# A change to a kernel

A Trainium2 kernel in raw Bass. Each change is traced through the code before it is run; then its result is given, and at the end why.

## The inputs

The reference program's inputs, by name, type and shape:

~~~text
x: float32 [6250, 512]
src: int32 [100000]
dst: int32 [100000]
L0_gnn_t_emb: float32 [256]
L0_gnn_W: float32 [512, 512]
L0_gnn_b: float32 [512]
L0_gnn_Wt: float32 [256, 512]
L0_gnn_bt: float32 [512]
L1_gnn_Wl1: float32 [512, 512]
L1_gnn_Wr1: float32 [512, 512]
L1_gnn_b1: float32 [512]
L1_gnn_Wl2: float32 [512, 512]
L1_gnn_Wr2: float32 [512, 512]
L1_gnn_b2: float32 [512]
~~~

## The kernel

This version passes the check below. Parts that the changes do not touch are left out, as marked.

~~~python
import concourse.bass as bass
from concourse import mybir
from contextlib import ExitStack
def gnn_resnorm(nc, x, src, dst, t_emb, w0, b0, wt, bt, wl1t, wr1t, b1, wl2t, wr2t, b2, out):
    fp32, bf16 = mybir.dt.float32, mybir.dt.bfloat16
    i32, i16 = mybir.dt.int32, mybir.dt.int16
    ALU, ACT = mybir.AluOpType, mybir.ActivationFunctionType
    N, D = x.shape
    E = src.shape[0]
    P = 128
    T = -(-N // P)
    TAIL = N - (T - 1) * P
# ... lines 13 to 15 left out
    H = P // 2
    WT = 2 * T
    WIN_BITS = 127
    assert WT + 1 <= WIN_BITS
    CH = 2
    GROUP = CH * P
    SLOTS = 8
    HR = 4
    FRONT = SLOTS * GROUP
    REAL = -(-(FRONT + E) // GROUP)
    NBLK = -(-REAL // SLOTS)
# ... lines 27 to 29 left out
    NC = NG * CH
# ... lines 31 to 68 left out
    GMAX = DW * (-(-CCOLS // CB) + 1)
    TWOS = [(t, min(2, T // 7 - t % (T // 7))) for t in range(T) if t % (T // 7) % 2 == 0]
    PAIRS = len(TWOS) // 7
    assert len(TWOS) == 7 * PAIRS
    HB = 34
    EPAD = NG * GROUP
    NB, BT = 7, T // 7
    assert EC % HB == 0 and NB * BT == T and EC // HB % 2 == 1
    assert CQ * QC == NC and CQ <= P and EPAD > FRONT + P * EC
    ctx = ExitStack()
    with ctx:
        def sb(name, shape, dt, scope=ctx):
            return scope.enter_context(nc.sbuf_tensor(name, shape, dt))
        def pb(name, shape, dt):
            return ctx.enter_context(nc.psum_tensor(name, shape, dt))
        def sem(name):
            return ctx.enter_context(nc.semaphore(name))
        src_rows = nc.dram_tensor("src_rows", [NG, GROUP], i32, kind="Internal").ap()
        dst_rows = nc.dram_tensor("dst_rows", [NG, GROUP], i32, kind="Internal").ap()
        table0 = nc.dram_tensor("table0", [T * P, D], fp32, kind="Internal").ap()
        rows32 = [nc.dram_tensor(f"rows32_{n}", [T * P, D], fp32, kind="Internal").ap() for n in range(1, NL)]
        tables = [table0] + rows32
# ... lines 91 to 101 stand in the diff
        ones = sb("ones", [P, P], fp32)
        ident = sb("ident", [P, P], fp32)
        iota_row = sb("iota_row", [P, P], bf16)
        iota_key = sb("iota_key", [P, KEYS], bf16)
        zeros = sb("zeros", [P, P], bf16)
        dinv = sb("dinv", [P, T], fp32)
        rcnt = sb("rcnt", [P, T], fp32)
        sums = sb("sums", [P, T], fp32)
        root = sb("root", [P, T], fp32)
        sqsum = sb("sqsum", [P, T], fp32)
        eps = sb("eps", [P, 1], fp32)
        unsorted = sb("unsorted", [1, 8], i32)
        start_blk = sb("start_blk", [1, 1], i32)
        counts = sb("counts", [P, CTILES, P], i16)
        cbuf = sb("cbuf", [P, P], fp32)
        lifted = sb("lifted", [P, 1], fp32)
        dense_first = sb("dense_first", [1, DW + 1], i32)
        dense_shift = sb("dense_shift", [1, DW + 1], i32)
        dense_seq = sb("dense_seq", [1, 2 * (DW + 1)], i32)
        key_base = sb("key_base", [P, DW + 1], fp32)
        idx_ring = sb("idx_ring", [P, 2 * SLOTS * CH], i32)
        early = ExitStack()
        dst_nat = sb("dst_nat", [P, EC], i32, early)
        dst_next = sb("dst_next", [P, EC], i32, early)
        late_ext = sb("late_ext", [P, EC], i32, early)
        dst_ext = sb("dst_ext", [P, EC], i32, early)
        dst_hi_i = sb("dst_hi_i", [P, EC], i32, early)
        dst_lo_i = sb("dst_lo_i", [P, EC], i32, early)
# ... lines 130 to 136 left out
        hpad = sb("hpad", [1, EPAD - E - FRONT], i32, early)
# ... lines 138 to 141 left out
        assert 4 * NC <= 4 * SLOTS * CH * H
# ... lines 143 to 146 left out
        end_w = sb("end_w", [P, WX], fp32, mid)
        grp_f = sb("grp_f", [P, 2, WX], fp32, mid)
        grp_i = sb("grp_i", [P, WT], i32, mid)
        grp_s = sb("grp_s", [P, WT], i32, mid)
        end_g = sb("end_g", [P, WT], fp32, mid)
        first_i = sb("first_i", [P, 2], i32, mid)
        first_f = sb("first_f", [P, 3], fp32, mid)
        iota_w = sb("iota_w", [P, WX], fp32, mid)
        iota_s = sb("iota_s", [P, SB], fp32, mid)
        pick = sb("pick", [P, SB + 2, WT], fp32, mid)
        ended_s = sb("ended_s", [P, SB], fp32, mid)
        ended_h = sb("ended_h", [P, 1], fp32, mid)
        ended_t = sb("ended_t", [P, 1], fp32, mid)
        rooted_w = sb("rooted_w", [P, 2], fp32, mid)
        rooted_f = sb("rooted_f", [P, 2], fp32, mid)
        rooted_i = sb("rooted_i", [P, 1], i32, mid)
        half_last = sb("half_last", [P, 1], fp32, mid)
        node_mask = sb("node_mask", [P, DW + 1], fp32, mid)
        dense_f = sb("dense_f", [1, 7, DW + 1], fp32, mid)
# ... lines 166 to 172 stand in the diff
        key = sb("key", [P, CCOLS], fp32, dense)
        oh_key = sb("oh_key", [P, BATCHES * KEYS, CB], bf16, dense)
        dense.close()
        W_right = sb("W_right", [P, KD, D], fp32)
        W = (W_left, W_right)
        agg = sb("agg", [P, D], fp32)
        aggT = sb("aggT", [P, D], fp32)
        half_sum = sb("half_sum", [H, D], fp32)
        sort = ExitStack()
        sort_gap = sb("sort_gap", [P, SORT_GAP], fp32, sort)
        sort_src = sb("sort_src", [P, EC], i32, sort)
        sort_dst = sb("sort_dst", [P, EC], i32, sort)
        sort_tile_i = sb("sort_tile_i", [P, EC], i32, sort)
        sort_tile = sb("sort_tile", [P, EC], fp32, sort)
        sort_skip = sb("sort_skip", [P, EC], fp32, sort)
        before = sb("before", [P, P], fp32, sort)
        not_before = sb("not_before", [P, P], fp32, sort)
        sort_oh = sb("sort_oh", [P, WX], fp32, sort)
        sort_at = sb("sort_at", [P, 2, WX], fp32, sort)
        place = sb("place", [P, 1], fp32, sort)
        place_i = sb("place_i", [P, 1], i32, sort)
        edge_val = sb("edge_val", [P, 2], i32, sort)
# ... lines 195 to 197 left out
        src_nat = sb("src_nat", [P, QC, P], i32, loads)
        drow_nat = sb("drow_nat", [P, QC, P], i32, loads)
# ... lines 200 to 205 left out
        raw = sb("raw", [P, SLOTS, CH, D], fp32)
        columns = ExitStack()
        src_i = sb("src_i", [P, CCOLS], i32, columns)
        part_i = sb("part_i", [P, CCOLS], i32, columns)
# ... lines 210 to 226 left out
        names = """edges_copied pad_made dst_loaded x_loaded consts_made oh_ready oh_used hist_done deg_made
            total_ps rows_loaded rows_cast src_ps dst_ps tabs_made loads_done bias_ps b0_made b0_all_ps bias_made x_biased ended_made
            staged_act staged_dve stage_stored0 stage_stored1 wl_loaded wr_loaded chain oh_made
            self_loaded sum_ready half_taken agg_ready aggT_done aggT_ready prod_ready prod_read next_made next_used
            own_added selfT_done selfT_ready root_ready root_added root_taken
            mean_ready squares_made rstd_ready norm_ready x_stored h_stored h_ready x_reloaded idx_copied
            out_stored start_made ranges_ps ranges_made c_made c_used c_ready c_taken cbuf_ready dense_done last_sum ended_ps ended_copied base_ps rel_made b_loaded end_copied b2_added slot_claimed x_tail_zero""".split()
        names += """order_read order_ps order_known sort_loaded sort_consts sort_oh_made sort_ranked sort_placed
            sort_counted sort_scattered sort_taken sort_read sort_made sort_done""".split()
        S = {n: sem(n) for n in names}
# ... lines 237 to 240 left out
        def tile_of_x(t1):
            return X2[:, bass.ds(t1 * D - D, D)]
        def free_again(n, L, uses):
            return L * (n == SLOTS - 1) + 1 + uses
        def rows_of(t1):
            return bass.ds((t1 % T) * P, P)
        def counts_read(L):
            return (0, OWN0, OWN0 + T + 2)[L]
        def first_block(eng):
            eng.wait_ge(S["start_made"], 1)
            return eng.value_load(start_blk[0:1, 0:1], min_val=0, max_val=B0MAX)
        def each_block(eng, b0, L, part, step=1):
# ... lines 253 to 256 left out
        def dense_bounds(which, table, w):
            return nc.values_load_multi_w_load_instructions(
                table[0:1, bass.ds(w, 2)], engines=[which], min_val=(0 if table is dense_first else -CB * GMAX),
                max_val=GMAX, skip_runtime_bounds_check_because="counts of batches, bounded by the capped number of edges")[1]
# ... lines 261 to 271 left out
        def column(per_node, t1):
            return per_node[:, bass.ds(t1 - 1, 1)]
        def product(L, t1):
            return prod_ps[:, :]
        def hidden(t1):
            return hbuf[:, :, :].rearrange("p b d -> p (b d)")[:, bass.ds((t1 % HID) * D, D)]
        def ended_before(which, g, groups):
            return nc.values_load_multi_w_load_instructions(
                ended[0:1, bass.ds(g, groups + 1)], engines=[which], min_val=0, max_val=WT,
                skip_runtime_bounds_check_because="a count of the windows, made by a sum of as many comparisons")[1]
        def halves_before(which, b):
            return nc.values_load_multi_w_load_instructions(
                halves[0:1, bass.ds(b * (SLOTS // HR), SLOTS // HR + 1)], engines=[which], min_val=0, max_val=WT,
                skip_runtime_bounds_check_because="a count of the windows, made by a sum of as many comparisons")[1]
        def rooted_before(which, b):
            return nc.values_load_multi_w_load_instructions(
                rooted[0:1, bass.ds(b * (SLOTS // HR), SLOTS // HR + 1)], engines=[which], min_val=0, max_val=T,
                skip_runtime_bounds_check_because="held between 0 and T when it is made")[1]
# ... lines 290 to 293 left out
        def batches(eng, first, end, part):
            with eng.If(end > first):
                with eng.Fori(first & BATCH_BITS, end) as g:
                    part(g)
                eng.nop()
        def each(eng, first, end, part, most=WT):
            with eng.If(end > first):
                with eng.Fori(first & WIN_BITS, end) as w:
                    part(nc.s_assert_within(w + 1, 1, most, skip_runtime_bounds_check_because="a window or tile of the graph"))
                eng.nop()
# ... lines 304 to 313 left out
        def _(sp):
# ... lines 315 to 337 left out
            with sp.If(sp.value_load(unsorted[0:1, 0:1], min_val=0, max_val=EPAD) > 0):
# ... lines 339 to 393 left out
            with sp.Fori(0, T - 2) as t:
                t1 = nc.s_assert_within(t + 1, 1, T - 2, skip_runtime_bounds_check_because="the full tiles after the first")
                sp.wait_ge(S["norm_ready"], t1 + T)
                sp.dma_start(out[bass.ds(t1 * P, P), :], tile_of_x(t1)).then_inc(S["out_stored"], 16)
            sp.wait_ge(S["norm_ready"], 2 * T - 1)
            sp.dma_start(out[(T - 1) * P:N, :], X[0:TAIL, T - 2, :]).then_inc(S["out_stored"], 16)
            sp.wait_ge(S["norm_ready"], 2 * T)
            sp.dma_start(out[0:P, :], X[:, T - 1, :]).then_inc(S["out_stored"], 16)
            sp.wait_ge(S["out_stored"], 16 * T)
        @block.gpsimd
        def _(pool):
            nc.gpsimd.memset(hpad[0:1, :], PAD).then_inc(S["pad_made"], 1)
            nc.gpsimd.memset(X[:, T - 2, :], 0.0).then_inc(S["x_tail_zero"], 1)
            nc.gpsimd.memset(lifted[:, :], float(T * P))
            nc.gpsimd.iota(iota_lo[:, :, :], [[1, P], [0, HB]], base=0, channel_multiplier=0,
                           allow_small_or_imprecise_dtypes=True)
            nc.gpsimd.memset(zeros[:, :], 0.0)
            nc.gpsimd.memset(ones[:, :], 1.0)
            nc.gpsimd.memset(ended[0:1, 0:1], 0)
            nc.gpsimd.memset(halves[0:1, 0:1], 0)
            nc.gpsimd.memset(rooted[0:1, 0:1], 0)
# ... lines 415 to 422 stand in the diff
                           allow_small_or_imprecise_dtypes=True).then_inc(S["consts_made"], 1)
            pool.wait_ge(S["consts_made"], 1)
            nc.gpsimd.affine_select(out=lifted[:, :], in_=lifted[:, :], compare_op=ALU.is_ge, fill=0.0, base=-CAP,
                                    pattern=[[0, 1]], channel_multiplier=1)
            nc.gpsimd.affine_select(out=ident[:, :], in_=ident[:, :], compare_op=ALU.not_equal, fill=1.0, base=0,
                                    pattern=[[-1, P]], channel_multiplier=1).then_inc(S["consts_made"], 1)
            pool.wait_ge(S["hist_done"], 1)
            nc.gpsimd.iota(key_base[:, :], [[KEYS, DW + 1]], base=-P * T, channel_multiplier=0,
                           allow_small_or_imprecise_dtypes=True)
            nc.gpsimd.iota(iota_w[:, :], [[1, WX]], base=0, channel_multiplier=0,
                           allow_small_or_imprecise_dtypes=True)
            nc.gpsimd.affine_select(out=node_mask[:, :], in_=ones[:, 0:DW + 1], compare_op=ALU.is_gt, fill=0.0, base=0,
                                    pattern=[[NODE, DW + 1]], channel_multiplier=-1)
            nc.gpsimd.iota(iota_s[:, :], [[P, SB]], base=0, channel_multiplier=1,
                           allow_small_or_imprecise_dtypes=True).then_inc(S["consts_made"], 1)
            pool.wait_ge(S["order_known"], 1)
            with pool.If(pool.value_load(unsorted[0:1, 0:1], min_val=0, max_val=EPAD) > 0):
                pool.wait_ge(S["edges_copied"], 8 * 16)
                nc.gpsimd.affine_select(out=before[:, :], in_=ones[:, :], compare_op=ALU.is_gt, fill=0.0, base=0,
                                        pattern=[[1, P]], channel_multiplier=-1)
                nc.gpsimd.affine_select(out=not_before[:, :], in_=ones[:, :], compare_op=ALU.is_ge, fill=0.0, base=0,
                                        pattern=[[-1, P]], channel_multiplier=1).then_inc(S["sort_consts"], 1)
                last_edge = pool.to_reg(FRONT + E - 1)
                with pool.Fori(0, EC) as c:
                    pool.wait_ge(S["sort_placed"], c + 1)
                    for k, rows in enumerate((src_rows, dst_rows)):
                        pool.sem_inc(S["sort_taken"], 1)
                        nc.gpsimd.indirect_dma_start(
                            out=rows.rearrange("g (e a) -> (g e) a", a=1),
                            out_offset=bass.IndirectOffsetOnAxis(ap=place_i[:, 0:1], axis=0),
# ... lines 453 to 460 left out
            for L in range(NL):
# ... lines 462 to 468 left out
                def gather(i, half):
                    pool.wait_ge(S["idx_copied"], i + 1)
                    for n in range(SLOTS):
                        pool.wait_ge(slot_read[n], i + free_again(n, L, 0))
                        pool.sem_inc(S["slot_claimed"], 1)
                        for j in range(CH):
                            at = (half * SLOTS + n) * CH + j
                            nc.gpsimd.indirect_dma_start(
                                out=raw[:, n, j, :], out_offset=None, in_=tables[L][:, :],
                                in_offset=bass.IndirectOffsetOnAxis(ap=idx_ring[:, at:at + 1], axis=0),
# ... lines 479 to 484 left out
        def _(dve):
# ... lines 486 to 491 left out
            dve.sem_inc(S["prod_read"], PR + LAG)
            dve.sem_inc(S["agg_ready"], 1)
            dve.sem_inc(S["root_added"], 1 + LAG)
            dve.sem_inc(S["x_biased"], LAG)
            dve.sem_inc(S["mean_ready"], LAG)
            dve.sem_inc(S["rstd_ready"], LAG)
            dve.wait_ge(S["dst_loaded"], 16 * 8)
            dve.wait_ge(S["consts_made"], 2)
            link(v.tensor_scalar(late_ext[:, :], dst_nat[:, :], float(P), lifted[:, 0:1], ALU.is_lt, ALU.mult))
            link(v.tensor_tensor(dst_ext[:, :], dst_nat[:, :], late_ext[:, :], ALU.add))
            v.scalar_tensor_tensor(falls[:, :], dst_ext[:, :], 0.0, dst_next[:, :], ALU.add, ALU.is_gt,
# ... lines 503 to 510 left out
            def one_hots(b, half):
                dve.wait_ge(S["oh_used"], b + 1)
                lo_b = dst_lo[:, bass.ds(b * HB, HB)].unsqueeze(1).to_broadcast([P, P, HB])
                hi_b = dst_hi[:, bass.ds(b * HB, HB)].unsqueeze(1).to_broadcast([P, TX, HB])
                v.tensor_tensor(oh_lo[:, half, :, :], iota_lo[:, :, :], lo_b, ALU.is_equal)
                v.tensor_tensor(oh_hi[:, half, :, :], iota_lo[:, 0:TX, :], hi_b,
                                ALU.is_equal).then_inc(S["oh_ready"], 1)
# ... lines 518 to 525 left out
            link(v.tensor_tensor(deg[:, T - 1:T], cnt[:, 0:1], cnt[:, T:TX], ALU.add))
            v.tensor_scalar(dinv[:, :], deg[:, :], 1.0, None, ALU.add).then_inc(S["deg_made"], 1)
# ... lines 528 to 535 left out
            link(v.tensor_tensor_scan(end_w[:, :], ones[:, 0:WX], n_of, 0.0, ALU.mult, ALU.add))
            link(v.tensor_scalar(grp_f[:, 0, :], end_w[:, :], float(FRONT), None, ALU.add))
            v.tensor_scalar(grp_f[:, 1, :], grp_f[:, 0, :], -1.0, None, ALU.add)
# ... lines 539 to 542 left out
            v.tensor_scalar(first_f[:, 0:1], first_i[:, 1:2], float(2 * SLOTS), None, ALU.mult)
            link(v.tensor_scalar(first_f[:, 1:2], first_i[:, 1:2], float(2 * SLOTS // HR), None, ALU.mult))
            dve.wait_ge(S["consts_made"], 3)
            dve.wait_ge(S["order_known"], 1)
            with dve.If(dve.value_load(unsorted[0:1, 0:1], min_val=0, max_val=EPAD) > 0):
                dve.wait_ge(S["sort_loaded"], 32)
                dve.wait_ge(S["sort_consts"], 1)
                v.tensor_scalar(sort_tile_i[:, :], sort_dst[:, :], float(P), lifted[:, 0:1], ALU.is_lt,
                                ALU.mult).then_inc(S["sort_made"], 1)
                dve.wait_ge(S["sort_made"], 1)
                v.tensor_tensor(sort_dst[:, :], sort_dst[:, :], sort_tile_i[:, :], ALU.add).then_inc(S["sort_made"], 1)
# ... lines 554 to 559 left out
                v.tensor_scalar(sort_skip[:, :], sort_tile[:, :], float(WX), float(2 * EPAD), ALU.is_ge,
                                ALU.mult).then_inc(S["sort_done"], 1)
                dve.wait_ge(S["sort_done"], 1)
                with dve.Fori(0, EC) as c:
                    col = bass.ds(c, 1)
                    v.tensor_scalar(sort_oh[:, :], iota_w[:, :], sort_tile[:, col], None,
                                    ALU.is_equal).then_inc(S["sort_oh_made"], 1)
# ... lines 567 to 569 left out
                    v.tensor_tensor(sort_at[:, 0, :], aggT_ps[:, 0:WX], grp_f[:, 0, :],
                                    ALU.add).then_inc(S["sort_read"], 1)
# ... lines 572 to 575 left out
                    v.tensor_tensor(place_i[:, :], place[:, :], sort_skip[:, col],
                                    ALU.add).then_inc(S["sort_read"], 1)
                    dve.wait_ge(S["sort_read"], c * 3 + 3)
                    dve.sem_inc(S["sort_placed"], 1)
                    dve.wait_ge(S["sort_counted"], c + 1)
                    dve.wait_ge(S["sort_scattered"], (c + 1) * 32)
                dve.sem_inc(S["sort_done"], 1)
            dve.nop()
            dve.wait_ge(S["rows_loaded"], 32)
            v.tensor_scalar(drow_f[0:CQ, :, :], drow_nat[0:CQ, :, :], float(-P), None, ALU.add)
            v.tensor_scalar(src_f[0:CQ, :, :], src_nat[0:CQ, :, :], 0.0, float(N - 1), ALU.max,
                            ALU.min).then_inc(S["rows_cast"], 1)
            link(v.tensor_copy(grp_i[:, :], grp_f[:, 1, 2:WX]))
            link(v.tensor_scalar(grp_s[:, :], grp_i[:, :], 8, None, ALU.arith_shift_right))
            v.tensor_scalar(half_last[:, :], iota_s[:, 0:1], float(HR), float(HR - 1), ALU.mult, ALU.add)
            link(v.tensor_tensor(rooted_f[:, 0:1], iota_s[:, 0:1], first_f[:, 1:2], ALU.subtract))
            v.tensor_scalar(rooted_f[:, 1:2], rooted_f[:, 0:1], 0.0, float(T), ALU.is_ge, ALU.mult)
            link(v.tensor_scalar(rooted_f[:, 0:1], rooted_f[:, 0:1], -1.0 / ROUND_HALVES, 1.0 - 1.0 / ROUND_HALVES,
                                 ALU.mult, ALU.add))
            link(v.tensor_scalar(rooted_f[:, 0:1], rooted_f[:, 0:1], 0.0, None, ALU.max))
            link(v.tensor_tensor(rooted_f[:, 0:1], rooted_f[:, 0:1], rooted_f[:, 0:1], ALU.mult))
# ... lines 597 to 603 stand in the diff
            v.tensor_scalar(pick[:, SB, :], end_g[:, :], half_last[:, :], 0.0, ALU.is_le, ALU.add,
                            accum_out=ended_h[:, :])
            link(v.tensor_scalar(pick[:, SB + 1, 0:T], end_g[:, :].rearrange("p (t h) -> p t h", h=2)[:, :, 1],
                                 half_last[:, :], 0.0, ALU.is_le, ALU.add, accum_out=ended_t[:, :]))
            link(v.tensor_tensor(rooted_w[:, 0:1], ended_t[:, :], rooted_w[:, 1:2], ALU.max))
            v.tensor_tensor(rooted_w[:, 0:1], rooted_w[:, 0:1], rooted_f[:, 1:2], ALU.min).then_inc(S["ended_made"], 1)
            def biases():
                dve.wait_ge(S["bias_ps"], 1)
                dve.wait_ge(S["consts_made"], 2)
                v.tensor_copy(bin_row[0:1, :], selfT_ps[0:1, :]).then_inc(S["b0_made"], 1)
            def tile_end_counts():
                dve.wait_ge(S["ended_ps"], 1)
                v.tensor_copy(ended[0:1, 1:1 + NG], hist_ps[0:1, 0:NG])
                v.tensor_copy(rooted[0:1, 1:2 + NW], aggT_ps[0:1, 0:1 + NW])
                v.tensor_copy(halves[0:1, 1:2 + NW], aggT_ps[0:1, P:P + 1 + NW])
                v.tensor_copy(ended_f[0:1, :], hist_ps[0:1, 0:SB * P]).then_inc(S["ended_copied"], 1)
            def column_numbers():
                dve.wait_ge(S["tabs_made"], 2)
                link(v.tensor_copy(iota_ps[:, 0:H], iota_row[:, 0:H]))
            def relative_targets():
                dve.wait_ge(S["tabs_made"], 2)
                dve.wait_ge(S["base_ps"], 1)
                link(v.tensor_copy(dst_tab[:, :], dst_f[:, :]))
                link(v.scalar_tensor_tensor(
                    dst_f[:, CH:NC].rearrange("p (g j) -> p g j", j=CH),
                    hist_ps[:, 0:NG - 1].unsqueeze(2).to_broadcast([P, NG - 1, CH]), -float(H),
                    dst_f[:, CH:NC].rearrange("p (g j) -> p g j", j=CH), ALU.mult, ALU.add))
                v.tensor_scalar(dst_rel[:, 0:NC], dst_f[:, :], -1.0, float(H), ALU.max,
                                ALU.min).then_inc(S["rel_made"], 1)
                dve.wait_ge(S["rel_made"], 1)
            def ranges():
# ... lines 635 to 638 left out
                link(v.tensor_scalar(whole[:, 1:2], whole[:, 0:1], -1.0, 1.0, ALU.mult, ALU.add))
                link(v.tensor_scalar(pos[:, :], dense_rng_ps[0:1, 0:DW + 1], whole[:, 1:2], None, ALU.mult))
                v.tensor_scalar(whole[:, 2:3], end_w[0:1, 1:2], whole[:, 0:1], None, ALU.mult)
                link(v.tensor_scalar(dense_i[:, 0, :], pos[:, :], float(FRONT), None, ALU.add))
                link(v.tensor_scalar(dense_f[0:1, 2, :], pos[:, :], whole[:, 2:3], float(FRONT + P - 1), ALU.add, ALU.add))
# ... lines 644 to 647 left out
                link(v.tensor_scalar(dense_i[:, 0, 0:DW], dense_i[:, 1, 0:DW], CB - 1, None, ALU.add))
# ... lines 649 to 651 left out
                link(v.tensor_tensor_scan(dense_f[0:1, 4, 1:DW + 1], ones[0:1, 0:DW], dense_f[0:1, 3, 0:DW], 0.0, ALU.mult,
                                          ALU.add))
# ... lines 654 to 657 left out
                link(v.scalar_tensor_tensor(dense_f[0:1, 6, 0:DW], dense_f[0:1, 4, 0:DW], float(AHEAD),
                                            dense_f[0:1, 4, 1:DW + 1], ALU.add, ALU.min))
                v.tensor_copy(pairs[:, :, 1], dense_f[0:1, 6, :])
                link(v.tensor_copy(dense_f[0:1, 5, :], dense_i[:, 2, :]))
                v.scalar_tensor_tensor(dense_shift[:, :], dense_f[0:1, 4, :], float(-CB), dense_f[0:1, 5, :], ALU.mult,
                                       ALU.add).then_inc(S["ranges_made"], 1)
# ... lines 664 to 682 left out
            v.tensor_copy(dst_rel[:, NC:NC + SLOTS * CH], dst_rel[:, bass.ds(b0 * (SLOTS * CH), SLOTS * CH)]
                          ).then_inc(S["rel_made"], 1)
            dve.wait_ge(S["rel_made"], 2)
            def dense_columns():
# ... lines 687 to 689 left out
                link(v.scalar_tensor_tensor(key[:, :], dst_tab[:, 0:CCOLS], float(T), key[:, :], ALU.mult, ALU.add))
                link(v.tensor_scalar(part_i[:, :], src_i[:, :], P - 1, None, ALU.bitwise_and))
                link(v.tensor_copy(src_lo[:, :], part_i[:, :]))
            def dense_batch(w, g, shift):
# ... lines 694 to 696 left out
                v.tensor_tensor(oh_src[:, bass.ds((g & (BATCHES - 1)) * P, P), :], iota_row[:, :].unsqueeze(2).to_broadcast([P, P, CB]),
                                src_lo[:, bass.ds(c, CB)].unsqueeze(1).to_broadcast([P, P, CB]), ALU.is_equal)
                v.scalar_tensor_tensor(
                    oh_key[:, bass.ds((g & (BATCHES - 1)) * KEYS, KEYS), :], iota_key[:, :].unsqueeze(2).to_broadcast([P, KEYS, CB]),
                    key_base[:, bass.ds(w, 1)], key[:, bass.ds(c, CB)].unsqueeze(1).to_broadcast([P, KEYS, CB]),
                    ALU.add, ALU.is_equal).then_inc(S["c_made"], 1)
            def count_edges(i, half):
                w = i * 2 + half
                rest, first, ahead = nc.values_load_multi_w_load_instructions(
                    dense_seq[0:1, bass.ds(w * 2 + 1, 3)], engines=[mybir.EngineType.DVE], min_val=0, max_val=GMAX,
# ... lines 707 to 710 left out
            def first_batches():
                ahead = nc.values_load_multi_w_load_instructions(
                    dense_seq[0:1, 0:2], engines=[mybir.EngineType.DVE], min_val=0, max_val=GMAX,
# ... lines 714 to 716 left out
            def own_rows(L, r):
                if L == 1:
                    dve.wait_ge(S["root_ready"], r + (T * (L - 1) + 1))
                    v.tensor_tensor(tile_of_x(r), root_ps[:, :], b_all[:, :],
                                    ALU.add).then_inc(S["root_added"], 1)
                else:
                    v.tensor_tensor(tile_of_x(r), b_all[:, :], tile_of_x(r),
                                    ALU.add).then_inc(S["b2_added"], 1)
                    dve.wait_ge(S["b2_added"], r)
                    dve.wait_ge(S["root_ready"], r + (T * (L - 1) + 1))
                    v.tensor_tensor(tile_of_x(r), root_ps[:, :], tile_of_x(r),
                                    ALU.add).then_inc(S["root_added"], 1)
            def finish(L, t1):
# ... lines 730 to 735 left out
                if L == 1:
                    v.scalar_tensor_tensor(tile_of_x(t1), product(L, t1), scale, tile_of_x(t1), ALU.mult,
                                           ALU.add).then_inc(S["prod_read"], 1)
                    return
                v.scalar_tensor_tensor(tile_of_x(t1), product(L, t1), scale, tile_of_x(t1), ALU.mult, ALU.add,
# ... lines 741 to 744 left out
            def add_halves(L, w1, h):
                if h == 0:
                    dve.wait_ge(S["aggT_done"], tile_at(w1, 0) + T * L)
                if h == 0:
                    dve.wait_ge(S["half_taken"], w1 + WT * L)
                    v.tensor_tensor(agg[0:H, :], sum_ps[0:H, 0:D], half_sum[:, :], ALU.add).then_inc(S["agg_ready"], 1)
                    return
                with dve.If(w1 > WT - 1):
                    dve.wait_ge(S["half_taken"], WT * (L + 1))
                    v.tensor_tensor(agg[H:P, :], sum_ps[0:H, D:2 * D], half_sum[:, :], ALU.add).then_inc(S["last_sum"], 1)
                    dve.wait_ge(S["last_sum"], L + 1)
                    v.tensor_tensor(agg[:, :], dense_ps[:, :], agg[:, :], ALU.add).then_inc(S["agg_ready"], 1)
                with dve.Else():
                    dve.wait_ge(S["half_taken"], w1 + WT * L)
                    v.tensor_tensor(agg[H:P, :], sum_ps[0:H, D:2 * D], half_sum[:, :], ALU.add).then_inc(S["agg_ready"], 1)
                dve.nop()
            def own_part(t1):
                dve.wait_ge(S["agg_ready"], t1 * 2 + 1)
                v.scalar_tensor_tensor(agg[:, :], tile_of_x(t1), column(dinv, t1), agg[:, :], ALU.mult,
                                       ALU.add).then_inc(S["own_added"], 1)
                dve.wait_ge(S["own_added"], t1)
                v.tensor_tensor(tile_of_x(t1), selfT_ps[:, :], tile_of_x(t1), ALU.add).then_inc(S["x_biased"], 1)
            def norm(L, t1):
                ends = L // 2 * T
                dve.wait_ge(S["root_taken"], t1 + (ends + LAG))
                v.reciprocal(column(root, t1), column(root, t1)).then_inc(S["rstd_ready"], 1)
# ... lines 771 to 786 stand in the diff
                        dve.nop()
                        add_halves(L, w1, 0)
                    with dve.Else():
                        if L != 1:
                            with dve.If(w1 > NORM_AT):
                                norm(L, tile_at(w1, NORM_AT))
                            dve.nop()
                        add_halves(L, w1, 1)
                        if L == 0:
                            own_part(tile_at(w1, 0))
                    dve.nop()
                def half_block(which, cols, read, times):
                    dve.wait_ge(read, times)
                    v.tensor_tensor(
                        oh[:, which * HR:(which + 1) * HR, :, :].rearrange("p n j e -> p (n j) e"),
                        iota_ps[:, 0:H].unsqueeze(1).to_broadcast([P, HR * CH, H]),
                        dst_rel[:, cols].unsqueeze(2).to_broadcast([P, HR * CH, H]),
                        ALU.is_equal).then_inc(S["oh_made"], 1)
                def groups(i, b):
                    ends = halves_before(mybir.EngineType.DVE, b)
                    if L > 0:
                        rounds = rooted_before(mybir.EngineType.DVE, b)
                    for half in range(2):
                        if L > 0:
                            each(dve, rounds[half], rounds[half + 1], lambda r: own_rows(L, r), T)
                        else:
                            with dve.If(i < COUNT_BLOCKS):
# ... lines 814 to 823 stand in the diff
                    dve.wait_ge(S["stage_stored1"], 16 * 3 * PAIRS)
                    dense_columns()
                    first_batches()
                if L == 1:
                    dve.wait_ge(S["x_stored"], 16 * T)
                elif L == 2:
                    dve.wait_ge(S["x_reloaded"], 16 * T)
                if L > 0:
                    dve.wait_ge(S["b_loaded"], 16 * L)
                each_block(dve, b0, L, groups)
                if L == 1:
                    finish(L, T - 1)
                    finish(L, T)
                else:
                    norm(L, T - 2)
                    finish(L, T - 1)
                    norm(L, T - 1)
                    finish(L, T)
                    norm(L, T)
        @block.scalar
        def _(act):
            a = nc.scalar
            act.sem_inc(S["h_stored"], 16 * (HID + LAG))
            act.sem_inc(S["aggT_ready"], LAG)
            act.sem_inc(S["c_taken"], 2)
            act.sem_inc(S["squares_made"], LAG)
            act.sem_inc(S["root_taken"], LAG)
# ... lines 851 to 874 left out
            a.activation(idx_tab[:, NC:NC + 2 * SLOTS * CH], idx_tab[:, bass.ds(b0 * (SLOTS * CH), 2 * SLOTS * CH)],
                         ACT.Copy).then_inc(S["tabs_made"], 1)
            act.wait_ge(S["tabs_made"], 3)
            def next_indices(to_half, of_block):
                a.activation(idx_ring[:, bass.ds(to_half * (SLOTS * CH), SLOTS * CH)],
                             idx_tab[:, bass.ds(of_block * (SLOTS * CH), SLOTS * CH)],
                             ACT.Copy).then_inc(S["idx_copied"], 1)
            def next_counts(t1):
                a.activation(cbuf[:, :], counts[:, :, :].rearrange("p t n -> p (t n)")[:, bass.ds(t1 * P - P, P)], ACT.Copy,
# ... lines 884 to 886 left out
            def take_counts(w, of):
                act.wait_ge(S["c_ready"], w + 1)
                of_nodes = of[:, 0:KEYS].rearrange("p (n h) -> p h n", n=NODE)
                a.activation(counts[:, 0:T - 1, bass.ds(w * NODE, NODE)], of_nodes[:, 1:T, :], ACT.Copy)
                a.activation(counts[:, T - 1:T, bass.ds(w * NODE, NODE)], of_nodes[:, 0:1, :],
# ... lines 892 to 911 left out
            def window_end(L, w1):
# ... lines 913 to 923 left out
            def take_sum(L, w1, bank):
                act.wait_ge(S["sum_ready"], w1 + WT * L)
                act.wait_ge(S["agg_ready"], w1 + WT * L)
                a.activation(half_sum[:, :], sum_ps[H:P, bank * D:(bank + 1) * D],
# ... lines 928 to 933 left out
            def deviation(L, t1):
                ends = L // 2 * T
                junk = selfT[:, :] if L == 0 else hbuf[:, 0, :]
                act.wait_ge(S["mean_ready"], t1 + (ends + LAG))
                a.activation(junk, tile_of_x(t1), ACT.Square, bias=column(sums, t1),
                             accum_out=column(sqsum, t1)).then_inc(S["squares_made"], 1)
                act.wait_ge(S["squares_made"], t1 + (ends + LAG))
# ... lines 941 to 946 left out
            for L in range(NL):
# ... lines 948 to 953 left out
                def counts_of_half(i, half):
                    def taken(i):
                        take_counts(i * 2 + half, (root_ps, dense_ps)[half])
                        if half == 1:
# ... lines 958 to 960 left out
                    def ahead(d):
                        if half == 0:
# ... lines 963 to 968 left out
                def groups(i, b):
                    ends = halves_before(mybir.EngineType.Activation, b)
                    if L > 0:
                        rounds = rooted_before(mybir.EngineType.Activation, b)
                    for half in range(2):
                        if L > 0:
                            each(act, rounds[half], rounds[half + 1], lambda r: own_rows(L, r), T)
                        else:
                            counts_of_half(i, half)
                        each(act, ends[half], ends[half + 1], lambda w1: window_end(L, w1))
                    act.wait_ge(slot_full[SLOTS - 1], i * (16 * CH) + 16 * CH)
# ... lines 980 to 993 left out
                    rectify(L, T)
                    take_own(2)
                else:
                    deviation(L, T - 1)
                    deviation(L, T)
                    if L == 0:
                        act.wait_ge(S["dense_done"], OWN0)
                        next_counts(1)
                        take_own(1)
            act.wait_ge(S["self_loaded"], 16 * own_loads(3))
        @block.tensor
        def _(pe):
            mm = nc.tensor.matmul
            def clear(bank, cols):
                return mm(bank[:, 0:cols], zeros[:, :], zeros[:, 0:1].to_broadcast([P, cols]), start=True, stop=False,
                          skip_group_check=True)
            pe.sem_inc(S["oh_used"], 2)
            pe.sem_inc(S["c_used"], BATCHES)
            pe.sem_inc(S["aggT_done"], 1)
# ... lines 1013 to 1019 stand in the diff
            mm(aggT_ps[0:1, 0:1], fall_sum[:, :], ones[:, 0:1], start=True, stop=True).then_inc(S["order_ps"], 1)
            clear(hist_ps, TX)
            def count(b, half):
                pe.wait_ge(S["oh_ready"], b + 1)
                for c in range(HB):
                    last = mm(hist_ps[:, 0:TX], oh_lo[:, half, :, c], oh_hi[:, half, :, c], start=False, stop=False,
                              skip_group_check=True)
                last.then_inc(S["oh_used"], 1)
            with pe.Fori(0, EC // HB - 1, 2) as b:
                count(b, 0)
                count(b + 1, 1)
            count(EC // HB - 1, 0)
            mm(hist_ps[:, 0:TX], zeros[:, :], zeros[:, 0:TX], start=False, stop=True,
               skip_group_check=True).then_inc(S["hist_done"], 1)
            pe.wait_ge(S["deg_made"], 1)
            for h in range(2):
                total = mm(tmp_ps[h][:, 0:TX], ones[h * H:(h + 1) * H, :], cnt[h * H:(h + 1) * H, :], start=True, stop=True)
            total.then_inc(S["total_ps"], 1)
# ... lines 1038 to 1040 left out
            with pe.If(pe.value_load(unsorted[0:1, 0:1], min_val=0, max_val=EPAD) > 0):
# ... lines 1042 to 1070 left out
            b0 = first_block(pe)
            pe.wait_ge(S["ranges_made"], 1)
            pe.wait_ge(S["rel_made"], 1)
            def count_pairs(bank, g):
                pe.wait_ge(S["c_made"], g + 1)
                for c in range(CB):
                    last = mm(bank[:, 0:KEYS], oh_src[:, bass.ds((g & (BATCHES - 1)) * P, P), c],
                              oh_key[:, bass.ds((g & (BATCHES - 1)) * KEYS, KEYS), c], start=False, stop=False, skip_group_check=True)
                last.then_inc(S["c_used"], 1)
            def count_window(w, bank, first, end):
                pe.wait_ge(S["c_taken"], w + 1)
                clear(bank, KEYS)
                batches(pe, first, end, lambda g: count_pairs(bank, g))
                mm(bank[:, 0:1], zeros[:, :], zeros[:, 0:1], start=False, stop=True,
                   skip_group_check=True).then_inc(S["c_ready"], 1)
            def window_end(L, n, w1):
                win = w1 + WT * L
                with pe.If((w1 & 1) > 0):
                    after_sums(0).then_inc(S["sum_ready"], 1)
# ... lines 1090 to 1108 stand in the diff
                    pe.wait_ge(S["own_added"], t1)
                for k in range(KD):
                    last = nc.tensor.transpose(aggT_ps[:, k * P:(k + 1) * P], agg[:, k * P:(k + 1) * P], ident[:, :])
                last.then_inc(S["aggT_done"], 1)
            def weigh(L, t1):
                pe.wait_ge(S["wl_loaded"], 16 * (L + 1))
                pe.wait_ge(S["prod_read"], t1 + (T * L + LAG))
                pe.wait_ge(S["aggT_ready"], t1 + (T * L + LAG))
                for k in range(KD):
                    last = mm(product(L, t1), aggT[:, k * P:(k + 1) * P], W[0][:, k, :], start=(k == 0),
                              stop=(k == KD - 1))
                last.then_inc(S["prod_ready"], 1)
            def add_chunk(of, n, j, bank, fresh):
                return mm(sum_ps[j * H:(j + 1) * H, bank:bank + D], of[:, j, :], raw[:, n, j, :], start=fresh, stop=False,
                          skip_group_check=True)
            def after_sums(bank):
                return mm(sum_ps[:, bank:bank + 1], zeros[:, :], zeros[:, 0:1], start=False, stop=False,
                          skip_group_check=True)
            def by_weights(out_ps, xT, n, done):
# ... lines 1128 to 1141 left out
            def first_layer_dense(d, half):
                t1 = d * 2 + (1 + half)
                pe.wait_ge(S["self_loaded"], t1 * 16)
                pe.wait_ge(S["cbuf_ready"], t1)
                if half == 0:
# ... lines 1147 to 1159 left out
            for L in range(NL):
# ... lines 1161 to 1174 left out
                def first_layer_half(i, half):
                    def count(i):
                        first = nc.values_load_multi_w_load_instructions(
                            dense_first[0:1, bass.ds(i * 2 + half, 2)], engines=[mybir.EngineType.PE], min_val=0, max_val=GMAX,
                            skip_runtime_bounds_check_because="counts of batches, bounded by the capped number of edges")[1]
                        count_window(i * 2 + half, (root_ps, dense_ps)[half], first[0], first[1])
                    early_blocks(pe, i, count, lambda d: first_layer_dense(d, half))
                def groups(i, b):
                    ends = ended_before(mybir.EngineType.PE, b * SLOTS, SLOTS)
                    if L > 0:
                        rounds = rooted_before(mybir.EngineType.PE, b)
                    for n in range(SLOTS):
                        if n % HR == 0 and L > 0:
                            each(pe, rounds[n // HR], rounds[n // HR + 1], lambda r: own_rows(L, r), T)
                        elif n % HR == 0:
                            first_layer_half(i, n // HR)
                        group(i, n, ends[n], ends[n + 1])
                def group(i, n, first, end):
                    if n % HR == 0:
                        pe.wait_ge(S["oh_made"], i * (SLOTS // HR) + (n // HR + 1))
                    pe.wait_ge(slot_full[n], i * (16 * CH) + 16 * CH)
                    with pe.If((first & 1) > 0):
                        add_chunk(oh[:, n, :, :], n, 0, D, False).then_inc(slot_read[(n - 1) % SLOTS], 1)
                        add_chunk(oh[:, n, :, :], n, 1, D, False)
                    with pe.Else():
                        add_chunk(oh[:, n, :, :], n, 0, 0, False).then_inc(slot_read[(n - 1) % SLOTS], 1)
                        add_chunk(oh[:, n, :, :], n, 1, 0, False)
                    pe.nop()
                    with pe.If(end > first):
                        with pe.Fori(first & WIN_BITS, end) as w:
                            window_end(L, n, nc.s_assert_within(
                                w + 1, 1, WT, skip_runtime_bounds_check_because="a window of the graph"))
# ... lines 1207 to 1209 left out
                transpose_sum(L, T, WT * (L + 1) + 1)
# ... lines 1211 to 1230 left out
~~~

## The check

Each version is built for the chip and then run in the instruction-level simulator with its race detector on. The run must end, and the outputs must be finite and agree with the reference within bounds. A version can fail by a data race, a semaphore race, a deadlock, NaN or inf, wrong values, a read of memory that it has not written, or a refusal by the build. The simulator fills memory that was never written with NaN and refuses most reads of bytes that still belong to an earlier tile. The race detector takes semaphore waits and drains, with what follows from them, as order. Queue order serves between TensorE's matmuls and transposes, except in the row-tile case below; on another engine it does not order a compute instruction's write after an earlier compute instruction's read, whatever the distance. It also counts as data races, when nothing orders them, two engines on one PSUM bank and 32-partition quadrant, reads included; two matmuls from different row tiles of one tiling mode into one bank and quadrant; and two Pool instructions in which different Q7 cores both read or both write the same 16 partitions, the cores being counted from each operand's start partition. A wait on an engine's compute instruction covers its earlier compute instructions. Most reads of SBUF or PSUM bytes last written under another tensor's name are refused, padding included.

## Change 1, to the kernel above

~~~diff
--- before.py
+++ after.py
@@ -91,11 +91,11 @@
         X = sb("X", [P, T, D], fp32)
         idx_tab = sb("idx_tab", [P, (NBLK + 2) * SLOTS * CH], i16)
         dst_tab = sb("dst_tab", [P, NC], i16)
-        dst_end = sb("dst_end", [P, CH], fp32)
-        win_base = sb("win_base", [P, WT + 1], fp32)
+        dst_end = sb("dst_end", [P, 2 * CH], fp32)
+        win_base = sb("win_base", [P, WT + 2], fp32)
         ended = sb("ended", [1, 1 + NG], i32)
         halves = sb("halves", [1, 2 + NW], i32)
-        end_at = sb("end_at", [1, WT], i32)
+        end_at = sb("end_at", [1, WT + 1], i32)
         dst_rel = sb("dst_rel", [P, (NBLK + 1) * SLOTS * CH], bf16)
         rooted = sb("rooted", [1, 2 + NW], i32)
         b_all = sb("b_all", [P, D], fp32)
@@ -166,7 +166,7 @@
         dense_i = sb("dense_i", [1, 4, DW + 1], i32, mid)
         mid.close()
         oh = sb("oh", [P, SLOTS, CH, H], fp32)
-        oh_next = sb("oh_next", [P, CH, H], fp32)
+        oh_next = sb("oh_next", [P, 2 * CH, H], fp32)
         W_left = sb("W_left", [P, KD, D], fp32)
         dense = ExitStack()
         src_lo = sb("src_lo", [P, CCOLS], bf16, dense)
@@ -415,8 +415,9 @@
             nc.gpsimd.memset(counts[:, T:CTILES, :], 0)
             nc.gpsimd.iota(iota_key[:, :], [[1, KEYS]], base=0, channel_multiplier=0,
                            allow_small_or_imprecise_dtypes=True)
-            nc.gpsimd.iota(win_base[:, :], [[H, WT + 1]], base=0, channel_multiplier=0,
+            nc.gpsimd.iota(win_base[:, 0:WT + 1], [[H, WT + 1]], base=0, channel_multiplier=0,
                            allow_small_or_imprecise_dtypes=True)
+            nc.gpsimd.memset(win_base[:, WT + 1:WT + 2], float(H))
             nc.gpsimd.memset(eps[:, :], EPS)
             nc.gpsimd.memset(ident[:, :], 0.0)
             nc.gpsimd.iota(iota_row[:, :], [[1, P]], base=0, channel_multiplier=0,
@@ -597,7 +598,8 @@
             link(v.tensor_scalar(rooted_i[:, :], rooted_f[:, 0:1], -float(T), float(T), ALU.mult, ALU.add))
             link(v.tensor_copy(rooted_w[:, 1:2], rooted_i[:, :]))
             link(v.tensor_scalar(end_g[:, :], grp_s[:, :], first_f[:, 0:1], float(REAL - 1), ALU.max, ALU.min))
-            v.tensor_copy(end_at[0:1, :], end_g[0:1, :])
+            v.tensor_copy(end_at[0:1, 0:WT], end_g[0:1, :])
+            v.tensor_copy(end_at[0:1, WT:WT + 1], end_g[0:1, 0:1])
             for q in range(SB):
                 v.tensor_scalar(pick[:, q, :], end_g[:, :], iota_s[:, q:q + 1], 0.0, ALU.is_le,
                                 ALU.add, accum_out=ended_s[:, q:q + 1])
@@ -771,16 +773,19 @@
                 dve.wait_ge(S["rstd_ready"], t1 + (ends + LAG))
                 v.tensor_scalar(tile_of_x(t1), tile_of_x(t1), column(sums, t1), column(root, t1), ALU.add,
                                 ALU.mult).then_inc(S["norm_ready"], 1)
+            def targets_of_end(L, end, base, half):
+                g = dve.value_load(end_at[0:1, bass.ds(end, 1)], min_val=0, max_val=REAL - 1)
+                dve.wait_ge(S["next_used"], end + (WT * L + 1))
+                v.tensor_copy(dst_end[:, bass.ds((half & 1) * CH, CH)], dst_tab[:, bass.ds(g * CH, CH)]).then_inc(S["end_copied"], 1)
+                dve.wait_ge(S["end_copied"], end + (WT * L + 1))
+                for j in range(CH):
+                    made = v.tensor_scalar(oh_next[:, bass.ds((half & 1) * CH + j, 1), :].rearrange("p a e -> p (a e)"),
+                                           iota_row[:, 0:H], win_base[:, bass.ds(base, 1)],
+                                           dst_end[:, bass.ds((half & 1) * CH + j, 1)], ALU.add, ALU.is_equal)
+                made.then_inc(S["next_made"], 1)
             for L in range(NL):
                 def window_end(w1):
-                    g = dve.value_load(end_at[0:1, bass.ds(w1 - 1, 1)], min_val=0, max_val=REAL - 1)
-                    dve.wait_ge(S["next_used"], w1 + WT * L)
-                    v.tensor_copy(dst_end[:, :], dst_tab[:, bass.ds(g * CH, CH)]).then_inc(S["end_copied"], 1)
-                    dve.wait_ge(S["end_copied"], w1 + WT * L)
-                    for j in range(CH):
-                        made = v.tensor_scalar(oh_next[:, j, :], iota_row[:, 0:H], win_base[:, bass.ds(w1, 1)],
-                                               dst_end[:, j:j + 1], ALU.add, ALU.is_equal)
-                    made.then_inc(S["next_made"], 1)
+                    targets_of_end(L, w1, w1 + 1, w1 + 1)
                     with dve.If((w1 & 1) > 0):
                         with dve.If(w1 > FIN_AT):
                             finish(L, tile_at(w1, FIN_AT))
@@ -814,10 +819,11 @@
                                 count_edges(nc.s_assert_within(i, 0, COUNT_BLOCKS - 1,
                                                                skip_runtime_bounds_check_because="asked just here"), half)
                             dve.nop()
-                        each(dve, ends[half], ends[half + 1], window_end)
                         half_block(1 - half, bass.ds(b * (SLOTS * CH) + (half + 1) * HR * CH, HR * CH),
                                    slot_read[(SLOTS - 1, HR - 1)[half]], i + free_again((SLOTS - 1, HR - 1)[half], L, half))
+                        each(dve, ends[half], ends[half + 1], window_end)
                 if L == 0:
+                    targets_of_end(0, 0, 1, 1)
                     half_block(0, bass.ds(b0 * (SLOTS * CH), HR * CH), slot_read[HR - 1], free_again(HR - 1, L, 0))
                     dve.wait_ge(S["b0_all_ps"], 1)
                     dve.wait_ge(S["stage_stored0"], 16 * 4 * PAIRS)
@@ -1013,7 +1019,7 @@
             pe.sem_inc(S["root_ready"], 1)
             for n in range(SLOTS - 1):
                 pe.sem_inc(slot_read[n], 1)
-            pe.sem_inc(S["next_used"], 1)
+            pe.sem_inc(S["next_used"], 2)
             pe.sem_inc(S["prod_ready"], LAG)
             pe.wait_ge(S["consts_made"], 2)
             pe.wait_ge(S["order_read"], 1)
@@ -1090,19 +1096,20 @@
                     with pe.If(w1 > 1):
                         transpose_sum(L, tile_ended(w1), win)
                     pe.nop()
-                    add_next(n, win, 1)
+                    add_next(n, win, 1, 1)
                 with pe.Else():
                     after_sums(D).then_inc(S["sum_ready"], 1)
                     with pe.If(w1 > 2):
                         weigh(L, tile_at(w1, 2))
                     pe.nop()
-                    add_next(n, win, 0)
+                    add_next(n, win, 0, 0)
                 pe.nop()
-            def add_next(n, win, bank):
+            def add_next(n, win, bank, half):
                 pe.wait_ge(S["next_made"], win)
                 pe.wait_ge(S["agg_ready"], win)
-                add_chunk(oh_next, n, 0, bank * D, True)
-                add_chunk(oh_next, n, 1, bank * D, True).then_inc(S["next_used"], 1)
+                targets = oh_next[:, half * CH:(half + 1) * CH, :]
+                add_chunk(targets, n, 0, bank * D, True)
+                add_chunk(targets, n, 1, bank * D, True).then_inc(S["next_used"], 1)
             def transpose_sum(L, t1, sums):
                 pe.wait_ge(S["agg_ready"], sums)
                 if L == 0:
~~~

### Trace

1. Diff in order.
 - `dst_end` grows to `[P, 2 * CH]`, `win_base` to `[P, WT + 2]`, `end_at` to `[1, WT + 1]`.
 - `oh_next` grows to `[P, 2 * CH, H]`.
 - Pool: `iota` limited to `win_base[:, 0:WT + 1]`, and a new memset of column WT+1 to H.
 - DVE: `end_at[0:1, 0:WT]`, plus a copy of `end_g[0:1, 0:1]` into column WT.
 - DVE: new `targets_of_end(L, end, base, half)`, called in `window_end` with `(L, w1, w1 + 1, w1 + 1)` and once before L=0 with `(0, 0, 1, 1)`.
 - DVE: `each(..., window_end)` moves behind `half_block`.
 - PE: `next_used` starts at 2; `add_next` takes a half (1 for odd w1, 0 for even).

2. Indices. The old window w1 used `end_at[w1-1]` and `win_base[w1]`. The new prologue makes target 1 from `end_at[0]`, `win_base[1]`, half 1. Window 1 makes target 2 from `end_at[1]`, `win_base[2]`, half 0. Window w1=20 makes target 21 from `end_at[20]`, `win_base[21]`, half 1. Window WT makes the next layer's target 1 from `end_at[WT]`=`end_g[0]` and `win_base[WT+1]`=H, which equals `win_base[1]`. Its half is (WT+1)&1 = 1, since WT=2T is even. PE takes half 1 for odd w1 and half 0 for even w1. The values match those of the old form, also across layers.

3. Bounds. w1 is asserted within 1 to WT, so `end_at` is read at WT at most (size WT+1) and `win_base` at WT+1 at most (size WT+2). `(half & 1) * CH + j` is at most 3, in 4. Both pointer scalars are fp32, starting at partition 0, as the Trainium skill asks of two scalars in one VectorE instruction (one dtype). `finish` and `norm` show scalars with run-time offsets. The slice of one row followed by `rearrange` leaves one run of H elements. Legal.

4. Semaphores of the ring. `next_used` holds 2 plus the finished `add_next` calls. DVE in window w1 of layer L waits for w1+1+WT*L, so w1-1+WT*L calls are finished. Target w1+1 overwrites the half of target w1-1, whose reader is exactly call w1-1. For w1=1, L=0: wait 2, met by the initial value, and half 0 was never used. For w1=2: wait 3, met by call 1, which read half 1; target 3 writes half 1. For w1=WT, L=0: wait WT+1, call WT-1 finished. The prologue waits for 1. Closed.

5. `dst_end`: could its copy overwrite bytes that an earlier `tensor_scalar` still reads? Call w1-1 on PE came after `pe.wait_ge(S["next_made"], win)`, and that increment sits on the second `tensor_scalar` of target w1-1, covering the first one as well. DVE's `next_used` wait therefore orders the write. For the read, `end_copied` counts the prologue's 1 plus w1, and the wait is `end + (WT*L + 1)` = w1+1+WT*L. Exact.

6. PE side: `next_made >= win`. The prologue gives 1, so window 1 passes; target w is made in DVE window w-1. The last target of layer L serves win = 1+WT*(L+1). The final layer leaves one unused target, and no shown line waits for its consumer.

7. Initial data at the prologue. `end_at` was written by DVE before later `link` calls and before `dve.wait_ge(S["rel_made"], 2)`, whose increment is on a later DVE instruction; the sequencer's load is therefore ordered. `dst_tab` was written in `relative_targets`, before the `rel_made` increment. `win_base` comes from Pool before the `consts_made` increment, which is on a later instruction. Here the Trainium skill's warning matters: consecutive Pool instructions are no barrier between Q7 cores. The memset and the iota write different columns, both from partition 0, so each core meets only its own partitions. DVE waited for `consts_made` 2 and 3. Closed.

8. Does the earlier first write of `oh_next` meet live bytes of `mid` or `early`? `oh` is 8*2*64*4 = 4096 B, so `oh_next` covers offsets 4096 to 5120 of that region, against 4608 before. Visible `mid` tensors read by DVE are covered by the `rel_made` 2 wait; PE's reads of the end counts by `ended_ps`, `base_ps` and the range results. `early` is behind `hist_done` and the row loads. The placement of `bin_row` and the stages is left out, so their relation to `b0_all_ps` cannot be tested. Everything above moves up by 512 B together; where the total ends is also left out, and the growth is about half a KiB.

9. The moved loop: can `half_block` wait for a window that DVE has yet to serve? In half 0 it waits for `slot_read[7]` at i+L+1, incremented by PE's first chunk of group 0 in block i. PE needs for it `oh_made` of the first half (made in block i-1 or the prologue), the gather, its own rows or counts of half 0 (DVE's share stands before `half_block`), and windows of block i-1, which DVE has finished. In half 1 it waits for `slot_read[3]` at i+2: initial 1 plus group 4's first chunk in block i. That needs windows of groups 0 to 3, served at the end of half 0, and `oh_made` of the second half, made in half 0. No cycle.

10. Could PE window w, in the first half, need DVE window w+1, now held back? The old DVE window w+1 waited for `next_used` w+1 with initial 1, hence for call w at the end of PE window w. Such a need would already have been a cycle. The new wait has the same real count. `agg_ready` at win comes with its initial 1 from DVE window w-1. The hidden part of `first_layer_dense` is one part not testable, though it stands ahead of group 0 or 4 on PE, and DVE's `add_halves` depends on those groups anyway.

11. Does the earlier `half_block` overwrite `oh` still in use? Its `slot_read` increments sit on the following group's first chunk, after all PE reads of the half. TensorE matmuls complete in program order per the Trainium skill. `add_next` reads `oh_next`, not `oh`. Unchanged protection.

12. Weighing. No fault follows from the printed lines. The riskiest new access is the overwrite of `oh_next` one window ahead, closed by `dve.wait_ge(S["next_used"], end + (WT * L + 1))` with initial 2. Second is the moved loop, closed by the order of steps 9 and 10. What remains is hidden allocation and register use. The forecast is a pass.

Verdict before the run: it passes the check (chance of passing: 80 in 100).

### Result

The version passed the check. It also gave the right result on a Trainium2 chip.

## Why change 1 passed

A near version failed with a data race:

~~~text
RaceCondition: Single-core race (core 0)
WRITE(dst_end) without proper synchronization with prior op READ(dst_end) which is DVE instruction #1078, but this WRITE is only synchronized with DVE instructions through #1077.
Prior Instruction I-2066 : DVE TensorScalarPtr out=[dt.float32@oh_next_set:R[DVE_tmp_2064][[256, 128], [1, 64]]] in=[dt.bfloat16@iota_row_set:[[128, 128], [1, 64]], dt.float32@win_base_set:R[DVE_tmp_2069][[100, 128], [1, 1]], dt.float32@dst_end_set:[[2, 128], [1, 1]]] op0=AluOpType.add reverse0=False op1=AluOpType.is_equal reverse1=False apply_transpose=False is_tensor_scalar_addr=False is_scalar_tensor_tensor=False is_tensor_tensor_scan=False negate_second_output=False 
[cut]
~~~

From that version to this one:

~~~diff
--- before.py
+++ after.py
@@ -92,5 +92,5 @@
         idx_tab = sb("idx_tab", [P, (NBLK + 2) * SLOTS * CH], i16)
         dst_tab = sb("dst_tab", [P, NC], i16)
-        dst_end = sb("dst_end", [P, CH], fp32)
+        dst_end = sb("dst_end", [P, 2 * CH], fp32)
         win_base = sb("win_base", [P, WT + 2], fp32)
         ended = sb("ended", [1, 1 + NG], i32)
@@ -777,10 +777,10 @@
                 g = dve.value_load(end_at[0:1, bass.ds(end, 1)], min_val=0, max_val=REAL - 1)
                 dve.wait_ge(S["next_used"], end + (WT * L + 1))
-                v.tensor_copy(dst_end[:, :], dst_tab[:, bass.ds(g * CH, CH)]).then_inc(S["end_copied"], 1)
+                v.tensor_copy(dst_end[:, bass.ds((half & 1) * CH, CH)], dst_tab[:, bass.ds(g * CH, CH)]).then_inc(S["end_copied"], 1)
                 dve.wait_ge(S["end_copied"], end + (WT * L + 1))
                 for j in range(CH):
                     made = v.tensor_scalar(oh_next[:, bass.ds((half & 1) * CH + j, 1), :].rearrange("p a e -> p (a e)"),
                                            iota_row[:, 0:H], win_base[:, bass.ds(base, 1)],
-                                           dst_end[:, j:j + 1], ALU.add, ALU.is_equal)
+                                           dst_end[:, bass.ds((half & 1) * CH + j, 1)], ALU.add, ALU.is_equal)
                 made.then_inc(S["next_made"], 1)
             for L in range(NL):
~~~

The change makes targets one window ahead: DVE in window w1 writes target w1+1. It could most easily have broken at the copy into `dst_end`. `pe.sem_inc(S["next_used"], 2)` and `dve.wait_ge(S["next_used"], end + (WT * L + 1))` prove only that, in layer 0, PE call w1-1 has finished. That call waited for `next_made`, so the `tensor_scalar` reads of target w1-1 are covered. The reads of target w1, the latest on DVE, are not.

The version stays right because `dst_end[:, bass.ds((half & 1) * CH, CH)]` writes the half last read for target w1-1. The near version wrote all of `dst_end[:, :]` each time. Its message names a `dst_end` write against a `TensorScalarPtr` read, DVE #1078, with synchronization only through #1077. Likely #1077 is the previous copy, covered by `end_copied`, and #1078 the first read after it.

The unchanged kernel also had one `dst_end`. There window w1 made target w1, so the same real count covered the immediately preceding reads.

The deciding rule is the checker's: queue order outside TensorE does not order a compute instruction's write after an earlier compute instruction's read. The message applies it. Whether the near version's race would show on a chip was not run.

The trace in hindsight. The forecast was right, and step 5 asked the deciding question, about overwriting `dst_end`; it closed it through `next_made` and `next_used`, without naming the two halves. Step 12 ranks `oh_next` as riskiest; the near failure was in `dst_end`.

Step 8's 512 B is the growth of `oh_next` alone; `dst_end`, `win_base` and `end_at` grow by 8, 4 and 4 B, before any padding. The counts in steps 2, 4, 5, 6 and 9 recount correctly.

Steps 8 and 10 rested partly on left-out lines, among them the placement of `bin_row` and the stages, and part of the body of `first_layer_dense`. The pass settles that the build found space and that the checked run met no refused read of stale bytes and no deadlock.

To carry over. When a producer in raw Bass is moved one step ahead by raising a semaphore's initial count, recheck every intermediate buffer the producer reads, not only the ring handed to the consumer: where the wait now proves only the step before last, each such buffer needs two copies, or a further wait or an explicit drain that covers its latest reads.
